# A change to a kernel

A Trainium2 kernel in raw Bass. Each change is traced through the code before it is run; then its result is given, and at the end why.

## The inputs

From the reference program:

~~~python
kernel_name = 'mk_vit_tower_cls_d2_tok_img256_r4_68784e'
~~~

The reference program's inputs, by name, type and shape:

~~~text
x: float32 [128, 1, 96, 96]
cls_tok: float32 [1, 1, 64]
L0_tok_W: float32 [7, 64]
L0_tok_b: float32 [64]
L0_attn_base_phases: float32 [2048, 64]
L0_attn_Wk1: float32 [64, 64]
L0_attn_bk1: float32 [64]
L0_attn_Wk2: float32 [64, 32]
L0_attn_bk2: float32 [32]
L0_attn_Wq1: float32 [64, 64]
L0_attn_bq1: float32 [64]
L0_attn_Wq2: float32 [64, 32]
L0_attn_bq2: float32 [32]
L0_attn_Wvc: float32 [64, 64]
L0_attn_bvc: float32 [64]
L0_attn_Wvp: float32 [64, 64]
L0_attn_bvp: float32 [64]
L0_attn_Wg1: float32 [64, 16]
L0_attn_bg1: float32 [16]
L0_attn_Wg2: float32 [16, 2]
L0_attn_bg2: float32 [2]
L0_attn_ln_g: float32 [64]
L0_attn_ln_b: float32 [64]
L0_attn_Wo: float32 [64, 64]
L0_attn_bo: float32 [64]
L0_ffn_Wg: float32 [8, 64]
L0_ffn_bg: float32 [8]
L0_ffn_W1: float32 [8, 256, 64]
L0_ffn_b1: float32 [8, 256]
L0_ffn_W2: float32 [8, 64, 256]
L0_ffn_b2: float32 [8, 64]
L1_attn_nu_log: float32 [64]
L1_attn_theta_log: float32 [64]
L1_attn_gamma_log: float32 [64]
L1_attn_B_re: float32 [64, 64]
L1_attn_B_im: float32 [64, 64]
L1_attn_C_re: float32 [64, 64]
L1_attn_C_im: float32 [64, 64]
L1_ffn_ln1_w: float32 [64]
L1_ffn_ln2_w: float32 [64]
L1_ffn_wq: float32 [64, 64]
L1_ffn_wk: float32 [32, 64]
L1_ffn_wv: float32 [32, 64]
L1_ffn_wo: float32 [64, 64]
L1_ffn_router_w: float32 [8, 64]
L1_ffn_w1: float32 [8, 170, 64]
L1_ffn_w2: float32 [8, 64, 170]
L1_ffn_w3: float32 [8, 170, 64]
~~~

## The kernel

This version passes the check below. Parts that the changes do not touch are left out, as marked.

~~~python
import numpy as np
import concourse.bass as bass
from concourse import mybir
from contextlib import ExitStack
F32 = mybir.dt.float32
F32R = mybir.dt.float32r
ALU = mybir.AluOpType
ACT = mybir.ActivationFunctionType
AX = mybir.AxisListType
B = 128
D = 64
L = 65
T = 5
NT = L // T
TOK = T * B
HALF = TOK // 2
E = 8
BG = 8
NBG = B // BG
IMG = 96
GRID = 8
# ... lines 22 to 25 left out
def need(eng, sem, value):
    if not isinstance(value, int) or value > 0:
        eng.wait_ge(sem, value)
def take_waits(eng, taken):
    eng.sem_inc(taken, 1)
class Room:
# ... lines 32 to 34 left out
    def sb(self, name, shape, dt=F32):
        return self.ctx.enter_context(self.nc.sbuf_tensor(f"{self.phase}_{name}", shape, dt))
    def ps(self, name, rows, cols):
        banks = -(-cols // 512)
        return self.ctx.enter_context(self.nc.psum_tensor(f"{self.phase}_{name}", [rows, banks * 512], F32))
    def sems(self, names):
        new = [self.nc.alloc_semaphore(f"{self.phase}_{n}") for n in names.split()]
        self.mine += new
        return new
# ... lines 44 to 48 left out
        self.eng, self.sem, self.total, self.k, self.i, self.per = eng, sem, 0, 0, 0, 0
# ... lines 50 to 67 left out
def norm_statistics(dve, chain, src, cen, sq, stats, rstd_asked, eps=EPS_LN):
    mean, var = stats[:, 0, :], stats[:, 1, :]
    chain.link(dve.tensor_reduce(mean, src, axis=AX.X, op=ALU.add))
# ... lines 71 to 87 left out
NH, HD = 4, 16
EARLY = dict(rowsT=32, tokW=512, tokb=512, cls=D, wkq1=128, wkq2=128, bkq2=1, wg1=16, wg2=2, wvc=D,
             wvp=128, phase=L, wo0=D, lng=1, lnb=1, ident=B, stack2=D, quarter=1, half_pi=1,
             feat_sign=1, sin_scale=1, sin_bias=1, causal0=L, pos_norm=L, descend=T * E)
LATE = dict(up0=CH0 * SPLIT, down0=2 * E * D, gate0=E, gbias0=E, b1=CH0, b2=E // 2,
            up1=2 * CH1 * SPLIT, down1=2 * E * D, gate1=E, ln1=1, ln2=D,
            bT=128, gamma=128, nu=1, theta=1, cT=D, c_sign=1, rotJ=128,
            wqx=128, wkx=128, fold=128, ropeq=L, ropek=L, wv=32, wo1=D, mask1=L)
def columns(widths):
    out, at = {}, 0
    for name, w in widths.items():
# ... lines 99 to 105 stand in the diff
    ROUNDS = B // (NBUF * 2 * CI)
    ec, _ = columns(EARLY)
    with ExitStack() as ctx:
        def sb(name, shape, dt=F32):
# ... lines 110 to 117 stand in the diff
        psH = [ctx.enter_context(nc.psum_tensor(f"ps_tok{k}", [128, GRID * D], F32)) for k in range(2)]
        rows_in, early_in, late_in = sem("rows_in"), sem("early_in"), sem("late_in")
# ... lines 120 to 127 stand in the diff
                sp.dma_start(early[:, ec["rowsT"]], dram_early[:, ec["rowsT"]]).then_inc(rows_in, 16)
                def load(n, k):
# ... lines 130 to 136 stand in the diff
                sp.dma_start(early[:, rest], dram_early[:, rest]).then_inc(early_in, 16)
                for n in range(1, ROUNDS):
                    for k in range(NBUF):
                        load(n, k)
# ... lines 141 to 168 stand in the diff
                pe.wait_ge(early_in, 16)
                for i in range(GRID):
                    need(pe, tok_out, i - 1)
                    pe.matmul(psH[i % 2][:, :], Z[:, i * B:(i + 1) * B], early[:, ec["tokW"]],
                              start=True, stop=True).then_inc(tok_mm, 1)
            @block.scalar
            def _(act):
                act.wait_ge(cols_mm, 1)
                act.copy(Z[:, 0:512], psZ[:, 0:512]).then_inc(cols_out, 1)
            @block.vector
            def _(dve):
# ... lines 180 to 186 stand in the diff
                dve.wait_ge(early_in, 16)
                dve.tensor_copy(h[:, 0, :], early[:, ec["cls"]]).then_inc(cls_out, 1)
                for i in range(GRID):
                    dve.wait_ge(tok_mm, i + 1)
                    dve.tensor_tensor(h[:, 1 + GRID * i:1 + GRID * (i + 1), :].rearrange("p j d -> p (j d)"),
                                      psH[i % 2][:, :], early[:, ec["tokb"]], ALU.add).then_inc(tok_out, 1)
def tiles(t, g):
# ... lines 194 to 204 stand in the diff
        cs = sb("cs", [128, L])
        cs_diag = sb("cs_diag", [128, L, D])
        project0(nc, early, c, h, n_all, minus_half, nT, phi, gate_diff)
        content0(nc, early, c, nT, phi, gate_diff, gates, cs, cs_diag)
        combine0(nc, early, c, h, n_all, minus_half, nT, phi, gates, cs, cs_diag)
def project0(nc, early, c, h, n_all, minus_half, nT, phi, gate_diff):
    with ExitStack() as ctx:
        room = Room(nc, ctx, "project0")
        sb, ps = room.sb, room.ps
        n_tile = sb("n_tile", [B, T, D])
# ... lines 215 to 221 stand in the diff
        psT, psL = shared[0:64, 0:TOK], shared[:, TOK:TOK + 2 * T]
        psG, psA, psB = ps("psG", 16, TOK), ps("psA", 128, TOK), ps("psB", 128, TOK)
        (p_step, p_rstd_asked, p_rstd, p_n, p_kept, p_T, p_nT, p_A, p_tanh1, p_B, p_tanh2, p_abs, p_G, p_relu,
         p_L, p_diff, p_ones, p_taken, p_first, p_table) = room.sems("step rstd_asked rstd n kept T nT A tanh1 B tanh2 abs G relu L diff ones taken first table")
        act_taken, = room.sems("act_taken")
# ... lines 227 to 233 stand in the diff
                    rstd_step(pool, stats, minus_half, p_rstd_asked, p_rstd, g + 1)
            @block.vector
            def _(dve):
# ... lines 237 to 256 left out
                def step(g, ahead):
                    relu(g)
# ... lines 259 to 265 stand in the diff
                    chain.leave(1)
                with dve.Fori(0, NT - 2) as g:
# ... lines 268 to 275 left out
            def _(act):
                def keep_norm(g):
                    act.wait_ge(p_n, g + 1)
                    take_waits(act, act_taken)
                    act.copy(n_all[:, bass.ds(g * T, T), :], n_tile[:, :, :]).then_inc(p_kept, 1)
                    act.wait_ge(p_T, g + 1)
                    take_waits(act, act_taken)
                    act.copy(nT[0:D, bass.ds(g * TOK, TOK)], psT[:, 0:TOK]).then_inc(p_nT, 1)
                def step(g, more):
                    act.wait_ge(p_A, g + 1)
                    need(act, p_B, g)
                    act.activation(tanh1[:, :], psA[:, 0:TOK], ACT.Tanh).then_inc(p_tanh1, 1)
                    if more:
                        keep_norm(g + 1)
                    act.wait_ge(p_B, g + 1)
                    need(act, p_abs, g)
                    act.activation(tanh2[:, :], psB[:, 0:TOK], ACT.Tanh, bias=early[:, c["bkq2"]]).then_inc(p_tanh2, 1)
                act.wait_ge(p_first, 1)
                act.activation(first[:, 1:2], first[:, 0:1], ACT.Tanh).then_inc(p_table, 1)
                keep_norm(0)
                with act.Fori(0, NT - 1) as g:
                    step(g, True)
                step(NT - 1, False)
            @block.tensor
            def _(pe):
# ... lines 301 to 306 left out
                        last = pe.transpose(psT[:, t * B:(t + 1) * B], n_tile[:, t, :], early[:, c["ident"]])
                    last.then_inc(p_T, 1)
                def first_layer(g):
# ... lines 310 to 316 stand in the diff
                    pe.wait_ge(p_nT, g + 1)
# ... lines 318 to 324 stand in the diff
                    pe.wait_ge(p_tanh1, g + 1)
# ... lines 326 to 330 left out
                def gates_second_layer(g, more):
                    pe.wait_ge(p_relu, g + 1)
                    need(pe, p_diff, g)
# ... lines 334 to 341 stand in the diff
                    if more:
                        transposes(g + 1)
                    second_layer(g)
# ... lines 345 to 351 stand in the diff
                    step(g, True)
                step(NT - 1, False)
# ... lines 354 to 363 left out
def content0(nc, early, c, nT, phi, gate_diff, gates, cs, cs_diag):
    HB = BG // 2
# ... lines 366 to 385 stand in the diff
                act.wait_ge(c_ang, 1)
                act.activation(cs[:, :], ang[:, :], ACT.Sin).then_inc(c_cs, 1)
# ... lines 388 to 400 stand in the diff
                    values(i + 1)
                    features(i + 2)
                values(NBG - 1)
            @block.tensor
            def _(pe):
                def values(i):
# ... lines 407 to 413 stand in the diff
                    need(pe, c_score, i * 2)
                    for b in range(BG):
# ... lines 416 to 418 left out
                def outputs(i):
# ... lines 420 to 422 left out
                    for b in range(BG):
                        last = pe.matmul(psO[:, b // HB, (b % HB) * L:(b % HB + 1) * L], val[:, b, :], score[:, b, :],
# ... lines 425 to 430 stand in the diff
                    outputs(i)
                    scores(i + 1)
                outputs(NBG - 1)
            @block.vector
            def _(dve):
# ... lines 436 to 442 left out
                dve.wait_ge(c_cs, 1)
                chain.link(dve.tensor_tensor(cs_norm[:, :], cs[:, :], early[:, c["pos_norm"]], ALU.mult))
                dve.tensor_tensor(cs_diag[:, :, :], early[:, c["stack2"]].unsqueeze(1).to_broadcast([128, L, D]),
# ... lines 446 to 457 stand in the diff
                def keep_outputs(i):
                    dve.wait_ge(c_O, i + 1)
                    for k in range(2):
                        out = phi[0:64, :].rearrange("p (t b) -> p b t", b=B)[:, bass.ds(i * BG + k * HB, HB), :]
                        last = dve.tensor_copy(out, psO[:, k, 0:HB * L].rearrange("s (b t) -> s b t", t=L))
# ... lines 463 to 468 stand in the diff
                    keep_outputs(i)
# ... lines 470 to 472 left out
def combine0(nc, early, c, h, n_all, minus_half, nT, content, gates, cs, cs_diag):
    with ExitStack() as ctx:
# ... lines 475 to 485 stand in the diff
        (m_step, m_ones, m_P, m_z, m_Q, m_ct, m_C, m_pos, m_con, m_rstd_asked, m_rstd, m_normed, m_N, m_NT,
         m_W, m_sum, m_h, m_taken) = room.sems(
             "step ones P z Q ct C pos con rstd_asked rstd normed N NT W sum h taken")
        act_taken, = room.sems("act_taken")
# ... lines 490 to 496 stand in the diff
            def _(dve):
# ... lines 498 to 552 left out
            def _(act):
# ... lines 554 to 560 stand in the diff
                    act.activation(normedT[0:D, :], psN[:, 0:TOK], ACT.Identity, bias=early[0:D, c["lnb"]],
                                   scale=early[0:D, c["lng"]]).then_inc(m_NT, 1)
                act.wait_ge(m_ones, 1)
                content_tile(0)
                content_tile(1)
                with act.Fori(0, NT - 2) as g:
                    transposed_norm(g)
                    content_tile(g + 2)
                transposed_norm(NT - 2)
                transposed_norm(NT - 1)
            @block.tensor
            def _(pe):
                ident = early[:, c["ident"]]
# ... lines 574 to 580 stand in the diff
                    need(pe, m_pos, g)
                    need(pe, m_con, g)
# ... lines 583 to 589 stand in the diff
                        last = pe.matmul(psQ[:, t, :], z[:, t, :], cs_diag[:, bass.ds(g * T + t, 1), :].squeeze(1),
                                         start=True, stop=True)
                    last.then_inc(m_Q, 1)
                def projection(g):
# ... lines 594 to 596 left out
                    for t in range(T):
                        last = pe.transpose(psN[:, t * B:(t + 1) * B], normed[:, t, :], ident)
                    last.then_inc(m_N, 1)
# ... lines 600 to 606 stand in the diff
                position_values(0)
# ... lines 608 to 620 left out
    for at, (values, place, top) in enumerate(((val, first, m1), (left, second, m2))):
        over = lambda x: x.unsqueeze(2).to_broadcast([B, T, E])
        yield from chain.spread(dve.tensor_reduce(top, values, axis=AX.X, op=ALU.max))
# ... lines 624 to 630 left out
def moe(nc, layer, late, early, src, resid, out, minus_half):
    c, ec = columns(LATE)[0], columns(EARLY)[0]
# ... lines 633 to 635 left out
    CPP = 4 if layer == 0 else 3
    UPG = PAIRS * 2 * CPP
    with ExitStack() as ctx:
        room = Room(nc, ctx, f"moe{layer}")
        sb, ps = room.sb, room.ps
# ... lines 641 to 657 left out
        psY = [ps(f"psY{k}", 128, HALF) for k in range(2)]
# ... lines 659 to 665 left out
        ident = early[:, ec["ident"]]
# ... lines 667 to 744 left out
            def _(sp):
                if layer == 1:
                    with sp.Fori(0, NT) as g:
                        sp.wait_ge(added, g + 1)
                        sp.dma_start(out[:, bass.ds(g * T, T), :], resid[:, bass.ds(g * T, T), :]).then_inc(stored, 16)
                    sp.wait_ge(stored, 16 * NT)
# ... lines 751 to 851 left out
                        dve.tensor_tensor(S["val"], logits, late[:, c["gbias0"]].unsqueeze(1).to_broadcast([B, T, E]),
                                          ALU.add).then_inc(L_read, 1)
# ... lines 854 to 875 left out
                        yield from chain.spread(dve.tensor_tensor(S["val"], S["prob"], over(V["rec"]), ALU.mult))
# ... lines 877 to 1034 left out
def recurrence(nc, late, early, h, minus_half):
    c, ec = columns(LATE)[0], columns(EARLY)[0]
# ... lines 1037 to 1066 stand in the diff
                    for t in range(T):
                        act.wait_ge(S_mm, g * T + (t + 1))
                        act.copy(s[:, t, :], psS[t % 2][:, 0:B]).then_inc(s_set, 1)
            @block.tensor
            def _(pe):
                def transposes(g):
# ... lines 1073 to 1077 left out
                    last.then_inc(T_mm, 1)
                def enter(g, t):
# ... lines 1080 to 1085 stand in the diff
                    for t in range(T):
                        need(pe, s_set, g * T + t)
                        pe.matmul(psS[t % 2][:, 0:B], lam[:, :], s[:, (t - 1) % T, :], start=False, stop=True).then_inc(S_mm, 1)
# ... lines 1089 to 1106 left out
            def _(dve):
                chain = Chain(dve, step)
                def norm(g, meanwhile=None):
# ... lines 1110 to 1112 left out
                    dve.wait_ge(rstd, g + 1)
                    need(dve, T_mm, g)
# ... lines 1115 to 1121 stand in the diff
                    dve.tensor_tensor(tile, tile, psY[:, 0:T * D], ALU.add).then_inc(added, 1)
                dve.wait_ge(exps, 4)
                chain.link(dve.tensor_copy(ang[:, 0:1], theta[:, :]))
                chain.link(dve.tensor_copy(ang[:, 1:2], theta[:, :]))
# ... lines 1126 to 1132 stand in the diff
                chain.link(dve.tensor_tensor(trig[:, :], trig[:, :], modulus[:, 0:1].to_broadcast([128, 2]), ALU.mult))
                chain.link(dve.tensor_scalar(lam_part[:, :], late[:, c["rotJ"]], trig[:, 0:1], None, ALU.mult))
                dve.scalar_tensor_tensor(lam[:, :], ident, trig[:, 1:2], lam_part[:, :], ALU.mult, ALU.add).then_inc(tables, 1)
# ... lines 1136 to 1149 left out
                residual(NT - 1)
# ... lines 1151 to 1157 stand in the diff
def project1(nc, late, early, h, x, minus_half, nT, qx, kx):
    c, ec = columns(LATE)[0], columns(EARLY)[0]
    with ExitStack() as ctx:
        room = Room(nc, ctx, "project1")
        sb, ps = room.sb, room.ps
# ... lines 1163 to 1175 stand in the diff
            def _(dve):
                chain = Chain(dve, step)
# ... lines 1178 to 1200 left out
                def keys(g):
                    rotate(g, K_mm, psK, "ropek", k_parts[:, :], k_parts_set)
                def queries(g):
# ... lines 1204 to 1216 left out
            def _(act):
# ... lines 1218 to 1224 stand in the diff
                    act.copy(tiles(kx, g), psF[:, 0:TOK]).then_inc(k_set, 1)
                transposed(0)
                with act.Fori(0, NT - 1) as g:
                    transposed(g + 1)
                    folded(g)
                folded(NT - 1)
            @block.tensor
            def _(pe):
                def transposes(g):
                    pe.wait_ge(n_set, g + 1)
                    need(pe, nT_set, g)
                    take_waits(pe, taken)
                    for t in range(T):
                        last = pe.transpose(psT[:, t * B:(t + 1) * B], n_tile[:, t, :], early[:, ec["ident"]])
# ... lines 1239 to 1248 stand in the diff
                    pe.wait_ge(k_parts_set, g + 1)
# ... lines 1250 to 1253 left out
                def step(g, more):
# ... lines 1255 to 1263 left out
def heads1(nc, late, early, nT, qx, kx):
    c, ec = columns(LATE)[0], columns(EARLY)[0]
    BF16 = mybir.dt.bfloat16
    NP = BG // 2
    HL = NH * L
    KP = 128
    with ExitStack() as ctx:
# ... lines 1271 to 1277 stand in the diff
        probT = [sb(f"probT{k}", [KP, 2 * NH, L]) for k in range(2)]
# ... lines 1279 to 1282 left out
        turned = ps("psP", L, 1024)[:, :].rearrange("s (b n) -> s b n", b=2)
        psP, psVal = turned[:, :, 0:HL], turned[:, :, 512 - BG // 2 * 32:]
        psY, psO = ps("psY", L, 512), ps("psO", L, 512)
# ... lines 1286 to 1288 left out
        def batches(t, i, rows):
            return t[rows, :].rearrange("p (t b) -> p b t", b=B)[:, bass.ds(i * BG, BG), :]
        act_taken, = room.sems("act_taken")
        with nc.Block() as block:
            @block.gpsimd
            def _(pool):
                pool.memset(kb[:, :, :, :], 0.0).then_inc(zeroed, 1)
                pool.wait_ge(zeroed, 1)
                for a in prob + probT:
                    ins = pool.memset(a[64:KP, :, :], 0.0)
                ins.then_inc(padded, 1)
                pool.wait_ge(padded, 1)
                pool.memset(val[:, :, :, :], 1.0).then_inc(consts, 1)
                pool.wait_ge(consts, 3)
                def values_in_place(i):
                    pool.wait_ge(fresh_set, i + 1)
                    need(pool, O_mm, i * NP)
                    take_waits(pool, pool_taken)
                    pool.tensor_copy(val[0:L, :, :, 0:HD].rearrange("s b g d -> s (b g) d"),
                                     fresh[:, :].rearrange("s (n d) -> s n d", d=HD)).then_inc(val_set, 1)
                with pool.Fori(0, NBG) as i:
                    values_in_place(i)
            @block.tensor
            def _(pe):
                def values_projected(i):
                    pe.wait_ge(nTb_set, i + 1)
# ... lines 1315 to 1321 stand in the diff
                        pe.wait_ge(qb_set, i + (k // NP + 1))
# ... lines 1323 to 1431 left out
                dve.tensor_copy(unit[:, :], early[0:L, ec["ident"]][:, 0:L]).then_inc(consts, 1)
# ... lines 1433 to 1443 left out
            def _(act):
                def transposed_norm(i):
# ... lines 1446 to 1452 stand in the diff
                    act.copy(qb[:, :, :].rearrange("p b t -> p t b"),
                             batches(qx, i, slice(0, 128)).rearrange("p b t -> p t b")).then_inc(qb_set, 1)
# ... lines 1455 to 1461 left out
                def keep_turned(i, k):
                    act.wait_ge(P_mm, i * NP + (k + 1))
                    need(act, O_mm, i * NP + (k - 1)) if k >= 2 else need(act, O_mm, i * NP)
# ... lines 1465 to 1471 stand in the diff
                    keep_turned(i, 1)
# ... lines 1473 to 1499 left out
def divide(dve, i, half, psO, inv, yb, O_mm, inv_set, yb_set, Y_mm, NP):
# ... lines 1501 to 1505 left out
    dve.tensor_tensor(yb[:, :, :].rearrange("t b (h d) -> t (b h) d", d=HD), heads[:, :, 0:HD],
                      inv[:, :].unsqueeze(2).to_broadcast([L, BG // 2 * NH, HD]), ALU.mult).then_inc(yb_set, 1)
def output1(nc, late, h, x, yT):
# ... lines 1509 to 1515 stand in the diff
        def over_tiles(eng, step):
# ... lines 1517 to 1522 left out
        with nc.Block() as block:
            @block.scalar
            def _(act):
                def stage(g, k):
                    need(act, W_mm, g - 1)
                    take_waits(act, act_taken)
                    act.copy(y_tile[k][:, :], tiles(yT, g)).then_inc(staged, 1)
                over_tiles(act, stage)
            @block.tensor
            def _(pe):
                def project(g, k):
# ... lines 1534 to 1540 stand in the diff
            @block.vector
            def _(dve):
                def residual(g, k):
                    dve.wait_ge(W_mm, g + 1)
                    xt, ht = (a[:, bass.ds(g * T, T), :].rearrange("b t d -> b (t d)") for a in (x, h))
                    dve.tensor_tensor(xt, xt, psW[k][:, 0:T * D], ALU.add).then_inc(x_set, 1)
                    dve.wait_ge(x_set, g + 1)
                    dve.tensor_tensor(ht, ht, xt, ALU.add).then_inc(h_set, 1)
                over_tiles(dve, residual)
def program(nc, x, early_d, late_d, out, phases=99):
    with ExitStack() as ctx:
        def sb(name, shape, dt=F32):
            return ctx.enter_context(nc.sbuf_tensor(name, shape, dt))
        early = sb("early", [128, columns(EARLY)[1]])
        late = sb("late", [128, columns(LATE)[1]])
# ... lines 1556 to 1564 stand in the diff
            recurrence(nc, late, early, h, minus_half)
# ... lines 1566 to 1569 left out
def resize_matrix(n):
    scale = n / GRID
    at = (np.arange(GRID) + 0.5) * scale - 0.5
# ... lines 1573 to 1585 left out
    rows = np.concatenate([m2 @ lo2 @ lo1, m2 @ hi2 @ lo1, m1 @ lo1, m1 @ hi1])
# ... lines 1587 to 1614 left out
    for name, at in cols.items():
# ... lines 1616 to 1641 left out
    wvp = np.concatenate([a["Wvp"], row(a["bvp"])])
# ... lines 1643 to 1654 left out
    p["gamma"] = over(np.tile(r["gamma_log"], 2), 64)
# ... lines 1656 to 1691 left out
~~~

## The check

Each version is built for the chip and then run in the instruction-level simulator with its race detector on. The run must end, and the outputs must be finite and agree with the reference within bounds. A version can fail by a data race, a semaphore race, a deadlock, NaN or inf, wrong values, a read of memory that it has not written, or a refusal by the build. The simulator fills memory that was never written with NaN and refuses most reads of bytes that still belong to an earlier tile. The race detector takes semaphore waits and drains, with what follows from them, as order. Queue order serves between TensorE's matmuls and transposes, except in the row-tile case below; on another engine it does not order a compute instruction's write after an earlier compute instruction's read, whatever the distance. It also counts as data races, when nothing orders them, two engines on one PSUM bank and 32-partition quadrant, reads included; two matmuls from different row tiles of one tiling mode into one bank and quadrant; and two Pool instructions in which different Q7 cores both read or both write the same 16 partitions, the cores being counted from each operand's start partition. A wait on an engine's compute instruction covers its earlier compute instructions. Most reads of SBUF or PSUM bytes last written under another tensor's name are refused, padding included.

## Change 1, to the kernel above

~~~diff
--- before.py
+++ after.py
@@ -99,7 +99,7 @@
         out[name] = slice(at, at + w)
         at += w
     return out, at
-def tokenizer(nc, x, dram_early, dram_late, early, late, h, minus_half):
+def tokenizer(nc, x, dram_early, dram_late, early, late, h, minus_half, nT):
     NR = 32
     CI = 8
     NBUF = 4
@@ -110,8 +110,8 @@
             return ctx.enter_context(nc.sbuf_tensor(name, shape, dt))
         def sem(name):
             return ctx.enter_context(nc.semaphore(name))
-        images = [sb(f"images{k}", [IMG, 2 * CI, IMG]) for k in range(NBUF)]
-        Y = sb("rows_done", [IMG, NR, B])
+        images = [sb(f"images{k}", [128, 2 * CI, IMG]) for k in range(NBUF)]
+        Y = sb("rows_done", [128, NR, B])
         Z = sb("maps", [128, GRID * B])
         psY = [ctx.enter_context(nc.psum_tensor(f"ps_rows{k}", [IMG, CI, NR], F32)) for k in range(2)]
         psZ = ctx.enter_context(nc.psum_tensor("ps_cols", [128, GRID * B], F32))
@@ -120,8 +120,8 @@
         x_in = [sem(f"x_in{k}") for k in range(NBUF)]
         rows_mm = [sem(f"rows_mm{k}") for k in range(2)]
         rows_out = [sem(f"rows_out{k}") for k in range(2)]
-        cols_mm, cols_out, tok_mm, tok_out, cls_out, half_set = (
-            sem(n) for n in ("cols_mm", "cols_out", "tok_mm", "tok_out", "cls_out", "half_set"))
+        cols_mm, cols_out, tok_mm, tok_out, cls_out, half_set, blank, ones = (
+            sem(n) for n in ("cols_mm", "cols_out", "tok_mm", "tok_out", "cls_out", "half_set", "blank", "ones"))
         with nc.Block() as block:
             @block.sync
             def _(sp):
@@ -130,7 +130,7 @@
                     for rows in rows_mm:
                         need(sp, rows, (n - 1) * NBUF + k + 1)
                     at = (n * NBUF + k) * 2 * CI
-                    sp.dma_start(images[k][:, :, :], x[:, at:at + 2 * CI, :]).then_inc(x_in[k], 16)
+                    sp.dma_start(images[k][0:IMG, :, :], x[:, at:at + 2 * CI, :]).then_inc(x_in[k], 16)
                 for k in range(NBUF):
                     load(0, k)
                 rest = slice(ec["rowsT"].stop, None)
@@ -141,28 +141,36 @@
                 sp.wait_ge(late_in, 16)
             @block.gpsimd
             def _(pool):
+                for k in range(NBUF):
+                    pool.memset(images[k][IMG:, :, :], 0.0).then_inc(blank, 1)
+                pool.memset(Y[IMG:, :, :], 0.0).then_inc(blank, 1)
+                pool.wait_ge(blank, NBUF + 1)
                 pool.memset(minus_half[:, :], -0.5).then_inc(half_set, 1)
                 pool.wait_ge(x_in[NBUF - 1], 16)
                 pool.dma_start(late[:, :], dram_late).then_inc(late_in, 16)
+                pool.wait_ge(half_set, 1)
+                pool.memset(nT[D:, :], 1.0).then_inc(ones, 1)
             @block.tensor
             def _(pe):
                 pe.wait_ge(rows_in, 16)
+                pe.wait_ge(blank, NBUF)
                 with pe.Fori(0, ROUNDS) as n:
                     for k in range(NBUF):
                         pe.wait_ge(x_in[k], (n + 1) * 16)
                         for p in range(2):
                             pe.wait_ge(rows_out[p], n * NBUF + k)
                             for b in range(CI):
-                                last = pe.matmul(psY[p][:, b, :], images[k][:, p * CI + b, :], early[0:IMG, ec["rowsT"]],
+                                last = pe.matmul(psY[p][:, b, :], images[k][:, p * CI + b, :], early[:, ec["rowsT"]],
                                                  start=True, stop=True)
                             last.then_inc(rows_mm[p], 1)
                 for p in range(2):
                     pe.wait_ge(rows_out[p], ROUNDS * NBUF)
+                pe.wait_ge(blank, NBUF + 1)
                 for rt in range(4):
                     src = Y[:, rt * GRID:(rt + 1) * GRID, :].rearrange("c i b -> c (i b)")
                     for half in range(2):
                         last = pe.matmul(psZ[rt * 32:(rt + 1) * 32, half * 512:(half + 1) * 512],
-                                         early[0:IMG, ec["rowsT"]], src[:, half * 512:(half + 1) * 512],
+                                         early[:, ec["rowsT"]], src[:, half * 512:(half + 1) * 512],
                                          start=True, stop=True)
                 last.then_inc(cols_mm, 1)
                 pe.wait_ge(cols_out, 2)
@@ -180,7 +188,7 @@
                 with dve.Fori(0, ROUNDS * NBUF) as n:
                     for p in range(2):
                         dve.wait_ge(rows_mm[p], n + 1)
-                        dve.tensor_copy(Y[:, :, bass.ds((n * 2 + p) * CI, CI)],
+                        dve.tensor_copy(Y[0:IMG, :, bass.ds((n * 2 + p) * CI, CI)],
                                         psY[p][:, :, :].rearrange("c b r -> c r b")).then_inc(rows_out[p], 1)
                 dve.wait_ge(cols_mm, 1)
                 dve.tensor_copy(Z[:, 512:1024], psZ[:, 512:1024]).then_inc(cols_out, 1)
@@ -194,11 +202,10 @@
     return t[:, bass.ds(g * TOK, TOK)]
 def pieces():
     return [(0, 512), (512, TOK - 512)]
-def attention0(nc, early, h, n_all, minus_half):
+def attention0(nc, early, h, n_all, minus_half, nT):
     c, _ = columns(EARLY)
     with ExitStack() as ctx:
         sb = Room(nc, ctx, "attention0").sb
-        nT = sb("nT", [D + 1, L * B])
         phi = sb("phi", [128, L * B])
         gate_diff = sb("gate_diff", [B, L])
         gates = sb("gates", [B, 2, L])
@@ -215,7 +222,7 @@
         cen, sq, stats = sb("cen", [B, T, D]), sb("sq", [B, T, D]), sb("stats", [B, 3, T])
         tanh1 = sb("tanh1", [128, TOK])
         tanh2 = sb("tanh2", [128, TOK])
-        gate_h = sb("gate_h", [32, TOK])
+        gate_h = sb("gate_h", [128, TOK])
         logits = sb("logits", [B, T, 2])
         first = sb("first", [1, 2])
         shared = ps("psTL", B, 1024)
@@ -227,7 +234,6 @@
         with nc.Block() as block:
             @block.gpsimd
             def _(pool):
-                pool.memset(nT[D:D + 1, :], 1.0).then_inc(p_ones, 1)
                 pool.memset(gate_h[:, :], 1.0).then_inc(p_ones, 1)
                 pool.memset(first[:, 0:1], 0.0).then_inc(p_first, 1)
                 with pool.Fori(0, NT) as g:
@@ -259,7 +265,7 @@
                     if ahead:
                         norm(g + 2)
                     phase(g)
-                dve.wait_ge(p_ones, 2)
+                dve.wait_ge(p_ones, 1)
                 for g in range(2):
                     chain.enter(0, NORM_LINKS)
                     norm(g)
@@ -310,7 +316,7 @@
                     pe.wait_ge(p_nT, g + 1)
                     need(pe, p_tanh1, g)
                     for at, n in pieces():
-                        last = pe.matmul(psA[:, at:at + n], early[0:D + 1, c["wkq1"]],
+                        last = pe.matmul(psA[:, at:at + n], early[:, c["wkq1"]],
                                          nT[:, bass.ds(g * TOK + at, n)], start=True, stop=True)
                     last.then_inc(p_A, 1)
                 def gates_first_layer(g):
@@ -318,7 +324,7 @@
                     need(pe, p_relu, g)
                     take_waits(pe, p_taken)
                     for at, n in pieces():
-                        last = pe.matmul(psG[:, at:at + n], early[0:D + 1, c["wg1"]],
+                        last = pe.matmul(psG[:, at:at + n], early[:, c["wg1"]],
                                          nT[:, bass.ds(g * TOK + at, n)], start=True, stop=True)
                     last.then_inc(p_G, 1)
                 def second_layer(g):
@@ -334,8 +340,8 @@
                     if more:
                         pe.wait_ge(p_nT, g + 2)
                     for t in range(T):
-                        last = pe.matmul(psL[:, 2 * t:2 * t + 2], gate_h[0:17, t * B:(t + 1) * B],
-                                         early[0:17, c["wg2"]], start=True, stop=True)
+                        last = pe.matmul(psL[:, 2 * t:2 * t + 2], gate_h[:, t * B:(t + 1) * B],
+                                         early[:, c["wg2"]], start=True, stop=True)
                     last.then_inc(p_L, 1)
                 def step(g, more):
                     gates_first_layer(g)
@@ -345,7 +351,7 @@
                     gates_second_layer(g, more)
                     if more:
                         first_layer(g + 1)
-                pe.wait_ge(p_ones, 2)
+                pe.wait_ge(p_ones, 1)
                 transposes(0)
                 first_layer(0)
                 with pe.Fori(0, NT - 1) as g:
@@ -366,20 +372,26 @@
     with ExitStack() as ctx:
         room = Room(nc, ctx, "content0")
         sb, ps = room.sb, room.ps
-        kf, qf = sb("key_feat", [64, BG, L]), sb("query_feat", [64, BG, L])
-        nTb = sb("nT_batches", [D + 1, BG, L])
-        val, score = sb("values", [L, BG, D]), sb("scores", [L, BG, L])
+        kf, qf = sb("key_feat", [128, BG, L]), sb("query_feat", [128, BG, L])
+        nTb = sb("nT_batches", [128, BG, L])
+        val, score = sb("values", [128, BG, D]), sb("scores", [128, BG, L])
         ang, turns = sb("ang", [128, L]), sb("turns", [128, L])
         cs_norm, th = sb("cs_norm", [128, L]), sb("gate_tanh", [B, L])
         psV, psS, psO = ps("psV", L, BG * D), ps("psS", L, 1024), ps("psO", D, 1024)
         psV = psV[:, :].rearrange("s (b d) -> s b d", d=D)
         psS = psS[:, :].rearrange("s (k n) -> s k n", k=2)
         psO = psO[:, :].rearrange("d (k n) -> d k n", k=2)
-        (c_step, c_feat, c_nTb, c_V, c_val, c_S, c_score, c_O, c_out, c_ang, c_cs, c_tanh, c_tab) = room.sems(
-            "step feat nTb V val S score O out ang cs tanh tab")
+        (c_blank, c_step, c_feat, c_nTb, c_V, c_val, c_S, c_score, c_O, c_out, c_ang, c_cs, c_tanh, c_tab) = room.sems(
+            "blank step feat nTb V val S score O out ang cs tanh tab")
         def batches(t, i, rows=slice(0, 64)):
             return t[rows, :].rearrange("p (t b) -> p t b", b=B)[:, :, bass.ds(i * BG, BG)]
         with nc.Block() as block:
+            @block.gpsimd
+            def _(pool):
+                pool.memset(kf[64:, :, :], 0.0).then_inc(c_blank, 1)
+                pool.memset(qf[64:, :, :], 0.0).then_inc(c_blank, 1)
+                pool.memset(val[64:, :, :], 0.0).then_inc(c_blank, 1)
+                pool.memset(score[64:, :, :], 0.0).then_inc(c_blank, 1)
             @block.scalar
             def _(act):
                 act.activation(th[:, :], gate_diff[:, :], ACT.Tanh, scale=0.5).then_inc(c_tanh, 1)
@@ -388,13 +400,14 @@
                 def features(i):
                     need(act, c_S, i)
                     for rows, dst in ((slice(0, 64), kf), (slice(64, 128), qf)):
-                        act.activation(dst[:, :, :].rearrange("p b t -> p t b"), batches(phi, i, rows), ACT.Sin,
+                        act.activation(dst[0:64, :, :].rearrange("p b t -> p t b"), batches(phi, i, rows), ACT.Sin,
                                        bias=early[rows, c["sin_bias"]], scale=early[rows, c["sin_scale"]]).then_inc(c_feat, 1)
                 def values(i):
                     act.wait_ge(c_V, i + 1)
                     need(act, c_O, i)
-                    act.copy(val[:, :, :], psV[:, :, :]).then_inc(c_val, 1)
+                    act.copy(val[0:L, :, :], psV[:, :, :]).then_inc(c_val, 1)
                 features(0)
+                act.wait_ge(c_blank, 4)
                 values(0)
                 features(1)
                 with act.Fori(0, NBG - 2) as i:
@@ -407,7 +420,7 @@
                     pe.wait_ge(c_nTb, i + 1)
                     need(pe, c_val, i)
                     for b in range(BG):
-                        last = pe.matmul(psV[:, b, :], nTb[:, b, :], early[0:D + 1, c["wvc"]], start=True, stop=True)
+                        last = pe.matmul(psV[:, b, :], nTb[:, b, :], early[:, c["wvc"]], start=True, stop=True)
                     last.then_inc(c_V, 1)
                 def scores(i):
                     pe.wait_ge(c_feat, i * 2 + 2)
@@ -425,6 +438,7 @@
                                          start=True, stop=True)
                     last.then_inc(c_O, 1)
                 values(0)
+                pe.wait_ge(c_blank, 4)
                 scores(0)
                 with pe.Fori(0, NBG - 1) as i:
                     values(i + 1)
@@ -446,12 +460,12 @@
                                   cs_norm[:, :].unsqueeze(2).to_broadcast([128, L, D]), ALU.mult).then_inc(c_tab, 1)
                 def take_norm(i):
                     need(dve, c_V, i)
-                    dve.tensor_copy(nTb[:, :, :].rearrange("p b t -> p t b"), batches(nT, i, slice(0, D + 1))).then_inc(c_nTb, 1)
+                    dve.tensor_copy(nTb[:, :, :].rearrange("p b t -> p t b"), batches(nT, i, slice(0, 128))).then_inc(c_nTb, 1)
                 def weigh_scores(i):
                     dve.wait_ge(c_S, i + 1)
                     need(dve, c_O, i)
                     for k in range(2):
-                        dve.tensor_tensor(score[:, k * HB:(k + 1) * HB, :],
+                        dve.tensor_tensor(score[0:L, k * HB:(k + 1) * HB, :],
                                           psS[:, k, 0:HB * L].rearrange("s (b t) -> s b t", t=L),
                                           early[0:L, c["causal0"]].unsqueeze(1).to_broadcast([L, HB, L]),
                                           ALU.mult).then_inc(c_score, 1)
@@ -463,6 +477,7 @@
                     last.then_inc(c_out, 1)
                 take_norm(0)
                 take_norm(1)
+                dve.wait_ge(c_blank, 4)
                 with dve.Fori(0, NBG - 2) as i:
                     weigh_scores(i)
                     take_norm(i + 2)
@@ -475,11 +490,11 @@
         room = Room(nc, ctx, "combine0")
         sb, ps = room.sb, room.ps
         z = sb("running", [128, T, B])
-        ct = sb("content_tile", [64, TOK])
+        ct = sb("content_tile", [128, TOK])
         mix, mix2 = sb("mix", [B, T, D]), sb("mix2", [B, T, D])
         cen, sq, stats = sb("cen", [B, T, D]), sb("sq", [B, T, D]), sb("stats", [B, 3, T])
         normed = sb("normed", [B, T, D])
-        normedT = sb("normedT", [D + 1, TOK])
+        normedT = sb("normedT", [128, TOK])
         psP, psN = ps("psP", 128, TOK), ps("psN", 64, TOK)
         psQ, psC, psW = (ps(name, B, T * D)[:, 0:T * D].rearrange("b (t d) -> b t d", d=D)
                          for name in ("psQ", "psC", "psW"))
@@ -490,7 +505,7 @@
         with nc.Block() as block:
             @block.gpsimd
             def _(pool):
-                pool.memset(normedT[D:D + 1, :], 1.0).then_inc(m_ones, 1)
+                pool.memset(normedT[D:, :], 1.0).then_inc(m_ones, 1)
                 with pool.Fori(0, NT) as g:
                     rstd_step(pool, stats, minus_half, m_rstd_asked, m_rstd, g + 1)
             @block.vector
@@ -554,7 +569,7 @@
                 def content_tile(g):
                     need(act, m_C, g)
                     take_waits(act, act_taken)
-                    act.copy(ct[:, :], content[0:64, bass.ds(g * TOK, TOK)]).then_inc(m_ct, 1)
+                    act.copy(ct[:, :], content[:, bass.ds(g * TOK, TOK)]).then_inc(m_ct, 1)
                 def transposed_norm(g):
                     act.wait_ge(m_N, g + 1)
                     need(act, m_W, g)
@@ -574,7 +589,7 @@
                 def position_values(g):
                     need(pe, m_z, g)
                     for at, n in pieces():
-                        last = pe.matmul(psP[:, at:at + n], early[0:D + 1, c["wvp"]],
+                        last = pe.matmul(psP[:, at:at + n], early[:, c["wvp"]],
                                          nT[:, bass.ds(g * TOK + at, n)], start=True, stop=True)
                     last.then_inc(m_P, 1)
                 def streams(g):
@@ -583,7 +598,7 @@
                     pe.wait_ge(m_ct, g + 1)
                     take_waits(pe, m_taken)
                     for t in range(T):
-                        last = pe.transpose(psC[:, t, :], ct[:, t * B:(t + 1) * B], ident[0:64, 0:64])
+                        last = pe.matmul(psC[:, t, :], ct[:, t * B:(t + 1) * B], ident[:, 0:64], start=True, stop=True)
                     last.then_inc(m_C, 1)
                     pe.wait_ge(m_z, g + 1)
                     for t in range(T):
@@ -600,7 +615,7 @@
                     pe.wait_ge(m_NT, g + 1)
                     need(pe, m_sum, g)
                     for t in range(T):
-                        last = pe.matmul(psW[:, t, :], normedT[:, t * B:(t + 1) * B], early[0:D + 1, c["wo0"]],
+                        last = pe.matmul(psW[:, t, :], normedT[:, t * B:(t + 1) * B], early[:, c["wo0"]],
                                          start=True, stop=True)
                     last.then_inc(m_W, 1)
                 pe.wait_ge(m_ones, 1)
@@ -1037,30 +1052,34 @@
     with ExitStack() as ctx:
         room = Room(nc, ctx, "recur")
         sb, ps = room.sb, room.ps
-        lam, in_w, out_w = sb("lambda", [128, 128]), sb("in_w", [64, 128]), sb("out_w", [128, D])
+        lam, in_w, out_w = sb("lambda", [128, 128]), sb("in_w", [128, 128]), sb("out_w", [128, D])
         modulus, theta = sb("modulus", [128, 1]), sb("theta", [128, 1])
         ang, turns, trig = sb("ang", [128, 2]), sb("turns", [128, 2]), sb("trig", [128, 2])
         lam_part = sb("lambda_part", [128, 128])
-        n_tile, nT = sb("n_tile", [B, T, D]), sb("nT", [D, L * B])
+        n_tile, nT = sb("n_tile", [B, T, D]), sb("nT", [128, L * B])
         cen, sq, stats = sb("cen", [B, T, D]), sb("sq", [B, T, D]), sb("stats", [B, 3, T])
         s = sb("state", [128, T, B])
         psT, psY = ps("psT", D, TOK), ps("psY", B, T * D)
         psS = [ps(f"psS{k}", 128, B) for k in range(2)]
-        (step, exps, ang_set, trig_set, tables, rstd_asked, rstd, n_set, T_mm, nT_set, S_mm, s_set, Y_mm, added, taken) = \
-            room.sems("step exps ang_set trig_set tables rstd_asked rstd n_set T_mm nT_set S_mm s_set Y_mm added taken")
+        (step, exps, ang_set, trig_set, tables, rstd_asked, rstd, n_set, T_mm, nT_set, S_mm, s_set, Y_mm, added, taken, blank) = \
+            room.sems("step exps ang_set trig_set tables rstd_asked rstd n_set T_mm nT_set S_mm s_set Y_mm added taken blank")
         ident = early[:, ec["ident"]]
         with nc.Block() as block:
             @block.gpsimd
             def _(pool):
-                with pool.Fori(0, NT) as g:
+                pool.memset(in_w[64:, :], 0.0).then_inc(blank, 1)
+                for g in range(NT):
+                    pool.memset(nT[64:, g * TOK:(g + 1) * TOK], 0.0).then_inc(blank, 1)
+                    pool.wait_ge(blank, g + 2)
                     rstd_step(pool, stats, minus_half, rstd_asked, rstd, g + 1)
+                    pool.wait_ge(rstd, g + 1)
             @block.scalar
             def _(act):
                 act.activation(modulus[:, :], late[:, c["nu"]], ACT.Exp).then_inc(exps, 1)
                 act.wait_ge(exps, 1)
                 act.activation(modulus[:, :], modulus[:, :], ACT.Exp, scale=-1.0).then_inc(exps, 1)
                 act.activation(theta[:, :], late[:, c["theta"]], ACT.Exp).then_inc(exps, 1)
-                act.activation(in_w[:, :], late[0:64, c["gamma"]], ACT.Exp).then_inc(exps, 1)
+                act.activation(in_w[0:64, :], late[0:64, c["gamma"]], ACT.Exp).then_inc(exps, 1)
                 act.wait_ge(ang_set, 1)
                 act.activation(trig[:, :], ang[:, :], ACT.Sin).then_inc(trig_set, 1)
                 with act.Fori(0, NT) as g:
@@ -1080,6 +1099,7 @@
                     pe.matmul(psS[t % 2][:, 0:B], in_w[:, :], nT[:, bass.ds(g * TOK + t * B, B)], start=True, stop=False)
                 def states(g, more):
                     pe.wait_ge(nT_set, g + 1)
+                    pe.wait_ge(blank, g + 2)
                     need(pe, s_set, g * T)
                     take_waits(pe, taken)
                     enter(g, 0)
@@ -1115,7 +1135,7 @@
                     dve.tensor_tensor(n_tile[:, :, :], cen[:, :, :], over_width(stats[:, 2, :]), ALU.mult).then_inc(n_set, 1)
                 def keep_transposed(g):
                     dve.wait_ge(T_mm, g + 1)
-                    dve.tensor_copy(tiles(nT, g), psT[:, 0:TOK]).then_inc(nT_set, 1)
+                    dve.tensor_copy(tiles(nT, g)[0:D, :], psT[:, 0:TOK]).then_inc(nT_set, 1)
                 def residual(g):
                     dve.wait_ge(Y_mm, g + 1)
                     tile = h[:, bass.ds(g * T, T), :].rearrange("b t d -> b (t d)")
@@ -1126,7 +1146,7 @@
                 reduced_angle(dve, chain, ang[:, 0:1], turns[:, 0:1], 0.0, 0.0)
                 reduced_angle(dve, chain, ang[:, 1:2], turns[:, 1:2], 0.25, PI / 2)
                 dve.sem_inc(ang_set, 1)
-                dve.tensor_tensor(in_w[:, :], in_w[:, :], late[0:64, c["bT"]], ALU.mult).then_inc(tables, 1)
+                dve.tensor_tensor(in_w[0:64, :], in_w[0:64, :], late[0:64, c["bT"]], ALU.mult).then_inc(tables, 1)
                 dve.tensor_scalar(out_w[:, :], late[:, c["cT"]], late[:, c["c_sign"]], None, ALU.mult).then_inc(tables, 1)
                 chain.link(dve.memset(s[:, T - 1, :], 0.0))
                 dve.wait_ge(trig_set, 1)
@@ -1151,7 +1171,7 @@
 def attention1(nc, late, early, h, x, minus_half):
     with ExitStack() as ctx:
         sb = Room(nc, ctx, "attention1").sb
-        nT, qx, kx = sb("nT", [D, L * B]), sb("queries", [128, L * B]), sb("keys", [128, L * B])
+        nT, qx, kx = sb("nT", [128, L * B]), sb("queries", [128, L * B]), sb("keys", [128, L * B])
         project1(nc, late, early, h, x, minus_half, nT, qx, kx)
         heads1(nc, late, early, nT, qx, kx)
         output1(nc, late, h, x, nT)
@@ -1163,13 +1183,16 @@
         cen, sq, stats = sb("cen", [B, T, D]), sb("sq", [B, T, D]), sb("stats", [B, 3, T])
         stats2, n_tile, k_parts = sb("stats2", [B, 3, T]), sb("n_tile", [B, T, D]), sb("k_parts", [128, TOK])
         psT, psQ, psK, psF = ps("psT", D, TOK), ps("psQ", 128, TOK), ps("psK", 128, TOK), ps("psF", 128, TOK)
-        (step, rstd_asked, rstd, x_set, rms_asked, rms, n_set, T_mm, nT_set, Q_mm, q_set, K_mm, k_parts_set, F_mm, k_set, taken) = \
-            room.sems("step rstd_asked rstd x_set rms_asked rms n_set T_mm nT_set Q_mm q_set K_mm k_parts_set F_mm k_set taken")
+        (step, rstd_asked, rstd, x_set, rms_asked, rms, n_set, T_mm, nT_set, Q_mm, q_set, K_mm, k_parts_set, F_mm, k_set, taken, blank) = \
+            room.sems("step rstd_asked rstd x_set rms_asked rms n_set T_mm nT_set Q_mm q_set K_mm k_parts_set F_mm k_set taken blank")
         act_taken, = room.sems("act_taken")
         with nc.Block() as block:
             @block.gpsimd
             def _(pool):
-                with pool.Fori(0, NT) as g:
+                for g in range(NT):
+                    need(pool, rms, g)
+                    pool.memset(nT[D:, g * TOK:(g + 1) * TOK], 0.0).then_inc(blank, 1)
+                    pool.wait_ge(blank, g + 1)
                     rstd_step(pool, stats, minus_half, rstd_asked, rstd, g + 1)
                     rstd_step(pool, stats2, minus_half, rms_asked, rms, g + 1)
             @block.vector
@@ -1218,7 +1241,7 @@
                 def transposed(g):
                     act.wait_ge(T_mm, g + 1)
                     take_waits(act, act_taken)
-                    act.activation(tiles(nT, g), psT[:, 0:TOK], ACT.Copy, scale=late[0:D, c["ln1"]]).then_inc(nT_set, 1)
+                    act.activation(tiles(nT, g)[0:D, :], psT[:, 0:TOK], ACT.Copy, scale=late[0:D, c["ln1"]]).then_inc(nT_set, 1)
                 def folded(g):
                     act.wait_ge(F_mm, g + 1)
                     take_waits(act, act_taken)
@@ -1239,10 +1262,11 @@
                     last.then_inc(T_mm, 1)
                 def product(g, psum, w, read, done):
                     pe.wait_ge(nT_set, g + 1)
+                    pe.wait_ge(blank, g + 1)
                     need(pe, read, g)
                     take_waits(pe, taken)
                     for at, n in pieces():
-                        last = pe.matmul(psum[:, at:at + n], late[0:D, c[w]], nT[:, bass.ds(g * TOK + at, n)],
+                        last = pe.matmul(psum[:, at:at + n], late[:, c[w]], nT[:, bass.ds(g * TOK + at, n)],
                                          start=True, stop=True)
                     last.then_inc(done, 1)
                 def fold(g):
@@ -1271,7 +1295,7 @@
         room = Room(nc, ctx, "heads1")
         sb, ps = room.sb, room.ps
         qb, kb = sb("queries_b", [128, BG, L]), sb("keys_b", [128, BG, NH, L])
-        nTb = sb("nT_b", [D, BG, L])
+        nTb = sb("nT_b", [128, BG, L])
         val = sb("values", [KP, BG, 2, HD + 1])
         fresh = sb("fresh", [L, BG * 2 * HD])
         prob = [sb(f"prob{k}", [KP, 2 * NH, L]) for k in range(2)]
@@ -1315,7 +1339,7 @@
                     take_waits(pe, taken)
                     for b in range(BG):
                         last = pe.matmul(psVal[:, b // (BG // 2), (b % (BG // 2)) * 32:(b % (BG // 2) + 1) * 32], nTb[:, b, :],
-                                         late[0:D, c["wv"]], start=True, stop=True)
+                                         late[:, c["wv"]], start=True, stop=True)
                     last.then_inc(V_mm, 1)
                 def scores(i, k):
                     if k % NP == 0:
@@ -1446,7 +1470,7 @@
                     need(act, V_mm, i)
                     take_waits(act, act_taken)
                     act.copy(nTb[:, :, :].rearrange("p b t -> p t b"),
-                             batches(nT, i, slice(0, D)).rearrange("p b t -> p t b")).then_inc(nTb_set, 1)
+                             batches(nT, i, slice(0, 128)).rearrange("p b t -> p t b")).then_inc(nTb_set, 1)
                 def queries(i):
                     need(act, S_mm, i * NP)
                     take_waits(act, act_taken)
@@ -1465,7 +1489,7 @@
                     act.copy(probT[k % 2][0:L, :, :].rearrange("s (b h) t -> s b (h t)", b=2), psP).then_inc(pT_set, 1)
                 def keep_outputs(i, half):
                     act.wait_ge(Y_mm, i * 2 + (half + 1))
-                    dst = nT[:, :].rearrange("p (t b) -> p b t", b=B)[:, bass.ds(i * BG + half * (BG // 2), BG // 2), :]
+                    dst = nT[0:D, :].rearrange("p (t b) -> p b t", b=B)[:, bass.ds(i * BG + half * (BG // 2), BG // 2), :]
                     take_waits(act, act_taken)
                     act.copy(dst, psY[0:D, 0:BG // 2 * L].rearrange("d (b t) -> d b t", t=L)).then_inc(y_set, 1)
                 def step(i, more):
@@ -1509,7 +1533,7 @@
     c, _ = columns(LATE)
     with ExitStack() as ctx:
         room = Room(nc, ctx, "output1")
-        y_tile = [room.sb(f"y_tile{k}", [D, TOK]) for k in range(2)]
+        y_tile = [room.sb(f"y_tile{k}", [128, TOK]) for k in range(2)]
         psW = [room.ps(f"psW{k}", B, T * D) for k in range(2)]
         staged, W_mm, x_set, h_set = room.sems("staged W_mm x_set h_set")
         act_taken, = room.sems("act_taken")
@@ -1534,7 +1558,7 @@
                     pe.wait_ge(staged, g + 1)
                     need(pe, x_set, g - 1)
                     for t in range(T):
-                        last = pe.matmul(psW[k][:, t * D:(t + 1) * D], y_tile[k][:, t * B:(t + 1) * B], late[0:D, c["wo1"]],
+                        last = pe.matmul(psW[k][:, t * D:(t + 1) * D], y_tile[k][:, t * B:(t + 1) * B], late[:, c["wo1"]],
                                          start=True, stop=True)
                     last.then_inc(W_mm, 1)
                 over_tiles(pe, project)
@@ -1556,9 +1580,10 @@
         h = sb("h", [B, L, D])
         n_all = sb("n_all", [B, L, D])
         minus_half = sb("minus_half", [B, T])
-        tokenizer(nc, x, early_d, late_d, early, late, h, minus_half)
-        if phases > 1:
-            attention0(nc, early, h, n_all, minus_half)
+        with nc.sbuf_tensor("attention0_nT", [128, L * B], F32) as nT:
+            tokenizer(nc, x, early_d, late_d, early, late, h, minus_half, nT)
+            if phases > 1:
+                attention0(nc, early, h, n_all, minus_half, nT)
         if phases > 2:
             moe(nc, 0, late, early, h, h, None, minus_half)
         if phases > 3:
~~~

### Trace

1. Inventory, in diff order.
- `tokenizer`: gains `nT`. `images[k]` and `Y` go from 96 to 128 partitions. New semaphores `blank` and `ones`; Pool memsets of rows 96: and of `nT[D:, :]`; image DMAs and the `Y` copy limited to `0:IMG`; matmuls use all rows of `rowsT`.
- `attention0`: `nT` comes from outside.
- `project0`: `gate_h` has 128 rows; one `p_ones` increment is dropped and waits go 2 to 1; `wkq1`, `wg1`, `wg2` full height.
- `content0`: `kf`, `qf`, `nTb`, `val`, `score` have 128 rows; a Pool block with four memsets and `c_blank`; writes cut to 0:64 or 0:L.
- `combine0`: `ct`, `normedT` have 128 rows; `normedT[D:]` memset; the `psC` transpose becomes a matmul.
- `recurrence`: `in_w`, `nT` have 128 rows; the Pool loop is unrolled with memsets, `blank` and an `rstd` wait.
- `attention1`, `project1`, `heads1`, `output1`: `nT`, `nTb`, `y_tile` have 128 rows; Pool memsets and `blank`.
- `program`: `nT` is allocated around tokenizer and attention0.

2. Tokenizer rows 96 to 127. Could PE read NaN there? Pool increments `blank` once per memset: images give 1 to 4, `Y` gives 5. PE has `pe.wait_ge(blank, NBUF)` = 4 before any image matmul and `pe.wait_ge(blank, NBUF + 1)` = 5 before reading `Y`. All increments come from Pool in its own order, so value 4 names the fourth memset. DMAs write partitions 0:96, memsets 96:128: disjoint. `early[:, ec["rowsT"]]` is loaded over all 128 partitions under `rows_in`; its extra rows meet zeros.

3. Q7 cores in the tokenizer. A memset from partition 96 puts core 0 on 96-111; `minus_half[:, :]` puts core 6 there. `pool.wait_ge(blank, NBUF + 1)` separates them. Then `nT[D:, :]` puts core 0 on 64-79, where `minus_half` had core 4; `pool.wait_ge(half_set, 1)` separates these. The five first memsets all start at 96, so their cores agree.

4. `ones` is never waited on. Does project0's PE see `nT[64:]` set? The memset lies in the tokenizer's `nc.Block`, and project0 opens another. The passing code hands `phi`, last written by DVE under `c_out`, to ACT in combine0 with no printed wait, and likewise `yT` after `y_set`, so it appears to rely on the end of a block as order. The same order covers `gate_h[:, :]` (core 4 on 64-79) against the `nT` memset (core 0). The block's own code is not printed; this stays a small residue.

5. Space. Per partition, `images` is 4·16·96·4 = 24576 B, `Y` 16384, `Z` 4096, and `nT` 65·128·4 = 33280, newly live in the tokenizer. Rows grow only in the partition direction, and the allocator reserves all 128 partitions anyway. Attention0 held `nT`, `phi` (33280) and `cs_diag` (16640) plus room buffers already, so the tokenizer's 78336 is not evidently a new peak. The full sum depends on `late`, whose constants are left out.

6. project0. `p_ones` now has one increment, from `gate_h`; DVE and PE wait for 1. Would a leftover wait for 2 hang? Both printed ones changed; none other is printed. `gate_h` rows 17 to 127 hold 1.0, and `nT` and `normedT` rows 65 to 127 hold 1.0, so `wg2`, `wkq1`, `wg1`, `wvc`, `wvp`, `wo0` need zero rows below their bias row. Each name owns its own columns, and the packing body is left out; wrong rows would be wrong values, but nothing printed puts anything there. Pool's following operands start at partition 0, so cores agree.

7. content0. The memsets all start at 64 for 64 partitions, a legal start, same cores. Row 64 of `val` and `score` is both zeroed and used (L = 65). ACT: `features(0)` writes only `dst[0:64]`, then `act.wait_ge(c_blank, 4)` before `values(0)` writes `val[0:L]`. DVE waits for 4 before `weigh_scores`. PE waits for 4 before `scores(0)`; outputs come later on that queue. Middle trips only rewrite 0:64 or 0:65, so rows 65: stay 0. `take_norm` copies all 128 rows of `nT`, all written: 0:64 by ACT, 64: by Pool, both under `nT`.

8. combine0. `ct` now copies `content[:, ...]`. Are rows 64:128 of `phi` written? `features` reads `batches(phi, i, slice(64, 128))` for every batch, so yes, and they are finite. `ct`ᵀ @ `ident[:, 0:64]` picks rows 0:63 and adds zeros: output [128, 64], as `psC[:, t, :]` wants. Five `start=True` writes clear bits of one bank but hit disjoint columns and accumulate nothing, which the Trainium skill's PSUM page allows. Operands are both SBUF, with K = 128.

9. combine0 on Pool: `normedT[D:]` has core 0 on 64-79; `rstd_step` on `stats` has core 4 there. There is no Pool wait on `m_ones` between them. But `pe.wait_ge(m_ones, 1)` precedes all PE work, and statistics are taken on the mix of PE results, so `m_rstd_asked` follows the memset. The DVE lines are left out; the previous one-row memset had the same core clash and the same chain.

10. recurrence. `in_w` memset makes `blank` 1, tile g makes it g+2. g = 0: wait 2, rstd_step, wait `rstd` 1. g = 6: `blank` 8, `rstd` 7. g = 12: `blank` 14, `rstd` 13. Each core regrouping (start 64 against start 0) has a completed wait between, both ways. PE `states(g)` waits `blank, g + 2`, matching. Could Pool's wait on `rstd` hang? It waits for its own finished operation. ACT writes `in_w[0:64]`, DVE scales 0:64, Pool 64:; disjoint. `tiles(nT, g)[0:D, :]` is 64 rows, as `psT` has.

11. project1. g = 0: memset, `blank` 1, wait, two steps from partition 0. g = 1: `need(pool, rms, 1)` orders the memset after both steps; g = 12 waits `rms` 12 and then `blank` 13. `product` waits `blank, g + 1`. Rows 64: are zero, so the lower rows of `wqx` and `wkx` do not matter provided they are finite; `late` is loaded whole.

12. heads1 and output1. ACT copies 128 rows of `nT` into `nTb`; rows 64: were zeroed for all 13 tiles in project1's block. `keep_outputs` writes `nT[0:D, :]`, leaving zeros, and keeps its `take_waits`. `y_tile` takes 128 rows and `wo1` is full height: zeros again. Waits between the write of `nT` and the earlier reads on ACT are those of the old code, now over more rows; Pool touches no `nT` here.

13. Row tiles: the shortened operands all became K = 128, so no new mixture of row tiles reaches one bank.

14. Weighing: no fault is found. The riskiest new access is PE's read of `nT[64:]` in project0 after `ones` goes unwaited, closed by the boundary between the two `nc.Block()`s; next are the overlapping row 64 of `val` and `score`, closed by `act.wait_ge(c_blank, 4)` and `dve.wait_ge(c_blank, 4)`, and the unseen zero rows of the packed weights. The forecast is a pass.

Verdict before the run: it passes the check (chance of passing: 85 in 100).

### Result

The version passed the check. It also gave the right result on a Trainium2 chip.

## Why change 1 passed

A near version failed with a data race:

~~~text
RaceCondition: Serialization hazard (Pool instruction with Q7 core 0 writing SBUF partitions 96-111 then Pool instruction with Q7 core 6 writing SBUF partitions 96-111): the earlier instruction is Pool instruction #9 and engine Pool is only synchronized with Pool instructions through #4 when the current instruction issues; two Q7 cores both reading, or both writing, the same 16 SBUF partitions at the same time can corrupt data and hang the Pool engine (seen on trn2 hardware). Make the Pool engine wait for the earlier instruction's completion before it issues the current one.
Earlier instruction:
[cut]
~~~

From that version to this one:

~~~diff
--- before.py
+++ after.py
@@ -145,7 +145,9 @@
                     pool.memset(images[k][IMG:, :, :], 0.0).then_inc(blank, 1)
                 pool.memset(Y[IMG:, :, :], 0.0).then_inc(blank, 1)
+                pool.wait_ge(blank, NBUF + 1)
                 pool.memset(minus_half[:, :], -0.5).then_inc(half_set, 1)
                 pool.wait_ge(x_in[NBUF - 1], 16)
                 pool.dma_start(late[:, :], dram_late).then_inc(late_in, 16)
+                pool.wait_ge(half_set, 1)
                 pool.memset(nT[D:, :], 1.0).then_inc(ones, 1)
             @block.tensor
@@ -1069,5 +1071,7 @@
                 for g in range(NT):
                     pool.memset(nT[64:, g * TOK:(g + 1) * TOK], 0.0).then_inc(blank, 1)
+                    pool.wait_ge(blank, g + 2)
                     rstd_step(pool, stats, minus_half, rstd_asked, rstd, g + 1)
+                    pool.wait_ge(rstd, g + 1)
             @block.scalar
             def _(act):
@@ -1187,5 +1191,7 @@
             def _(pool):
                 for g in range(NT):
+                    need(pool, rms, g)
                     pool.memset(nT[D:, g * TOK:(g + 1) * TOK], 0.0).then_inc(blank, 1)
+                    pool.wait_ge(blank, g + 1)
                     rstd_step(pool, stats, minus_half, rstd_asked, rstd, g + 1)
                     rstd_step(pool, stats2, minus_half, rms_asked, rms, g + 1)
~~~

The change lets Pool memsets start at partition 96 or 64 next to Pool work that starts at partition 0. Q7 cores are counted from the operand's start, so the memset of `Y[IMG:, :, :]` puts core 0 on 96-111, while `minus_half[:, :]` puts core 6 there. The near version's message names these two cores and these partitions. The pair is likely an `images` or `Y` memset against `minus_half`, since the instructions themselves are cut off. `pool.wait_ge(blank, NBUF + 1)` (value 5) now finishes all five memsets first.

The same rule applies at three more places of this diff, which the message does not reach:
- `pool.wait_ge(half_set, 1)` separates `minus_half` (core 4 on 64-79) from `nT[D:, :]` (core 0).
- In `recurrence`, the waits on `blank, g + 2` and `rstd, g + 1` separate the memsets from `rstd_step`, both ways.
- In `project1`, `need(pool, rms, g)` and the wait on `blank, g + 1` do so.

Whether each of these would have failed alone was not run.

The rule is in the message, which says Pool must wait for the earlier instruction's completion. The Trainium skill's page "GPSIMD Engine Reference" agrees that consecutive Pool instructions are not a barrier between Q7 cores. The simulator pass does not settle the chip; the separate chip run gave the right result.

The trace in hindsight. The forecast was right. Step 3 decided it: core 0 against core 6 on 96-111, closed by the wait on `blank`. Steps 10 and 11 closed the same question in the two loops, with values that recount correctly: `blank` 8 and `rstd` 7 at g = 6, 14 and 13 at g = 12, then `rms` 12 and `blank` 13. Step 4 guessed that the end of a block gives order, and step 9 rested on left-out DVE lines; steps 5 and 6 left the space total and the zero weight rows open. The pass settles these for this kernel as far as the check goes. Step 14 ranked the unwaited `ones` as riskiest, while the near version broke at the pair in step 3.

To carry over. When a change adds a Pool memset on upper partitions, count the Q7 cores from each operand's start partition, and look for a completion wait between it and each neighbouring Pool instruction with another start, in both directions inside a loop.
